# A change to a kernel

A Trainium2 kernel in Tile. Each change is traced through the code before it is run; then its result is given, and at the end why.

## The inputs

From the reference program:

~~~python
kernel_name = 'mk_conv_preact_d2_conv_nchw768_32eb48'
~~~

The reference program's inputs, by name, type and shape:

~~~text
x: float32 [2, 768, 64, 64]
L0_conv_in_proj_w: float32 [1536, 768]
L0_conv_conv_w: float32 [1536, 1, 3, 3]
L0_conv_conv_b: float32 [1536]
L0_conv_x_proj_w: float32 [56, 1536]
L0_conv_dt_w: float32 [1, 1536, 48]
L0_conv_dt_b: float32 [1, 1536]
L0_conv_A_log: float32 [1, 1536, 4]
L0_conv_D_param: float32 [1, 1536]
L0_conv_ln_g: float32 [1536]
L0_conv_ln_b: float32 [1536]
L0_conv_out_proj_w: float32 [768, 1536]
L1_conv_W_qkv: float32 [768, 768]
L1_conv_W_out: float32 [768, 768]
L1_conv_temp: float32 [12, 1]
~~~

## The kernel

This version passes the check below. Lines that stand in the diff are not repeated here, as marked.

~~~python
from contextlib import ExitStack
import concourse.bass as bass
import concourse.tile as tile
from concourse import mybir
from concourse._compat import with_exitstack
F32 = mybir.dt.float32
AF = mybir.ActivationFunctionType
ALU = mybir.AluOpType
AX = mybir.AxisListType
PSUM = bass.MemoryType.PSUM
DRAM = bass.MemoryType.DRAM
P = 128
NB, DM, H, W = 2, 768, 64, 64
L = H * W
DI = 2 * DM
R = DM // 16
NS = 4
RX = R + 2 * NS
KM = DM // P
KI = DI // P
G = 32
GC = DM // G
HEADS = 12
HD = DM // HEADS
EPS = 1e-5
TR = 8
TL = TR * W
NT = H // TR
NI = NB * NT
NQ0 = NI * KI
QL = 512
NQ = L // QL
NBLK = L // P
PC_W, PC_A, PC_D, PC_CB, PC_DB, PC_G, PC_B, PC_N = 0, 9, 13, 14, 15, 16, 17, 18
# ... lines 35 to 42 stand in the diff
XM = XD2 + R
def group_norm_stats(nc, pool, ps_tile, mv, gavg, gsel, mean, rstd):
    def group_average(src, dst):
        pg = ps_tile("pg")
        for k in range(KM):
            nc.tensor.matmul(pg[:G, 0:1], gavg[:, k, :], src[:, k : k + 1], start=(k == 0), stop=(k == KM - 1))
        gs = pool.tile([G, 1], F32, tag="gn_g", name="gs")
        nc.vector.tensor_copy(gs, pg[:G, 0:1])
        pb = ps_tile("pb")
        for k in range(KM):
            nc.tensor.matmul(pb[:, k : k + 1], gsel[:, k, :], gs, start=True, stop=True)
        nc.vector.tensor_copy(dst, pb[:, :KM])
    cm = pool.tile([P, KM], F32, tag="gn_cm", name="cm")
    nc.vector.tensor_copy(cm, mv[:, :, 0])
    group_average(cm, mean)
    d = pool.tile([P, KM], F32, tag="gn_d", name="d")
    nc.vector.tensor_sub(d, cm, mean)
    nc.vector.tensor_mul(d, d, d)
    nc.vector.tensor_add(d, d, mv[:, :, 1])
    var = pool.tile([P, KM], F32, tag="gn_var", name="var")
    group_average(d, var)
    nc.vector.tensor_scalar_add(var, var, EPS)
    sd = pool.tile([P, KM], F32, tag="gn_sd", name="sd")
# ... lines 66 to 78 stand in the diff
    bias_o = wp.tile([P, KM], F32, name="bias_o")
    xscale = [wp.tile([P, KM], F32, name=f"xscale{b}") for b in range(NB)]
    xbias = [wp.tile([P, KM], F32, name=f"xbias{b}") for b in range(NB)]
    xv = [x[b].rearrange("(k p) h w -> p k (h w)", p=P) for b in range(NB)]
# ... lines 83 to 146 stand in the diff
    psC = ctx.enter_context(tc.tile_pool(name="l0_psc", bufs=1, space=PSUM))
    psZ = ctx.enter_context(tc.tile_pool(name="l0_psz", bufs=1, space=PSUM))
# ... lines 149 to 179 stand in the diff
        wis[n] = w
    def load_wo(g):
        r = g % KI
# ... lines 183 to 225 stand in the diff
        for q, j in enumerate(PE_TAPS):
            nc.scalar.activation(dg[:, q, :], ident, AF.Copy, scale=pc[:, c, PC_W + j : PC_W + j + 1])
        dgs[a] = dg
    def taps_pe(a):
        xs, dg = xs_bufs[a % 2], dgs.pop(a)
        acc = psC.tile([P, 512], F32, tag="acc", name=f"acc{a}")
        for q, j in enumerate(PE_TAPS):
            dy, dx = divmod(j, 3)
            nc.tensor.matmul(
                acc, dg[:, q, :], xs[:, dy : dy + TR, dx : dx + W], start=(q == 0), stop=(q == len(PE_TAPS) - 1)
            )
        accs[a] = acc
    def taps_dve(a):
        c = a % KI
        xs, acc = xs_bufs[a % 2], accs.pop(a).rearrange("p (h w) -> p h w", w=W)
        u = slots.tile([P, TL], F32, tag="u", name=f"u{a}")
        us[a] = u
        for j in DVE_TAPS:
            dy, dx = divmod(j, 3)
            dst = u.rearrange("p (h w) -> p h w", w=W) if j == DVE_TAPS[-1] else acc
            nc.vector.scalar_tensor_tensor(
                dst, xs[:, dy : dy + TR, dx : dx + W], pc[:, c, PC_W + j : PC_W + j + 1], acc, ALU.mult, ALU.add
            )
    def silu(a):
        nc.scalar.activation(us[a], us[a], AF.Silu, bias=pc[:, a % KI, PC_CB : PC_CB + 1])
    def x_proj(a):
        i, c, b, t = where(a)
        if c == 0:
            pxs[i] = psX.tile([P, 512], F32, tag="px", name=f"px{i}")
        nc.tensor.matmul(pxs[i][:XM, :], xp_w[:, c, :], us[a], start=(c == 0), stop=(c == KI - 1))
    def x_dbl(i):
        nc.scalar.copy(xd, pxs.pop(i)[:XM, :])
        nc.sync.dma_start(bc_dr[i], xd[R : R + 2 * NS, :])
    def load_bc(i, h):
        nc.sync.dma_start(bc[:, h * NS : (h + 1) * NS, :], bc_dr[i][h * NS : (h + 1) * NS, :].partition_broadcast(P))
    def dt_pair(g):
        pz = psZ.tile([P, 2, 512], F32, tag="pz", name=f"pz{g}")
        for e in range(2):
            r = slice(e * XD2, e * XD2 + R)
            nc.tensor.matmul(pz[:, e, :], dt_w[r, (g % KI) // 2, :], xd[r, :], start=True, stop=True)
        pzs[g] = pz
    def softplus_pair(g):
        pz = pzs.pop(g)
        for e in range(2):
            deltas[g + e] = wk.tile([P, TL], F32, tag="delta", name=f"dl{g + e}", bufs=3)
            nc.scalar.activation(deltas[g + e], pz[:, e, :], AF.Softplus, bias=pc[:, (g + e) % KI, PC_DB : PC_DB + 1])
    def exps(g):
        c = g % KI
        for n in range(NS):
            nc.scalar.activation(das[g % 2][:, n, 1:], deltas[g], AF.Exp, scale=neg_a[:, c, n : n + 1])
    def du(g):
        dus[g] = wk.tile([P, TL], F32, tag="du", name=f"du{g}")
        nc.gpsimd.tensor_mul(dus[g], deltas.pop(g), us[g])
    def sum1(g):
        da = das[g % 2]
        nc.gpsimd.tensor_add(da[:, 0:2, 1:], da[:, 0:2, 1:], da[:, 2:4, 1:])
    def sum2(g):
        da = das[g % 2]
# ... lines 284 to 296 stand in the diff
        i, c, b, t = where(g)
        if t < NT - 1:
            nc.scalar.copy(state[c], s[:, :, TL])
    def tail(g):
        nc.vector.scalar_tensor_tensor(
            us[g], us[g], pc[:, g % KI, PC_D : PC_D + 1], das[g % 2][:, 0, 1:], ALU.mult, ALU.add
        )
    def square(g):
        sqs[g] = wk.tile([P, TL], F32, tag="sq", name=f"sq{g}", bufs=3)
        nc.scalar.activation(sqs[g], us[g], AF.Square)
    def sums_pair(g):
        i, c, b, t = where(g)
        if c == 0:
            sts[i] = psS.tile([P, 512], F32, tag="st", name=f"st{i}")
        st = sts[i]
        for j in range(4):
            e = j % 2
            src = us[g + e] if j < 2 else sqs.pop(g + e)
            nc.tensor.matmul(st[32 * j : 32 * (j + 1), :], ones[:, :32], src, start=(c == 0), stop=(c == KI - 2))
    def norm_sums(i):
        pt = wk.tile([P, TL], F32, tag="sq", name=f"pt{i}", bufs=3)
        nc.scalar.copy(pt, sts.pop(i))
        sqs["pt"] = pt
    def norm_rs(i):
        pt = sqs.pop("pt")
        pm = psZ.tile([P, 2, 512], F32, tag="pz", name=f"pm{i}")
        for e in range(2):
            nc.tensor.matmul(pm[:, e, :], comb[:, e, :], pt, start=True, stop=True)
        mu2 = wk.tile([P, TL], F32, tag="sq", name=f"mu2_{i}", bufs=3)
        nc.scalar.activation(mu2, pm[:, 0, :], AF.Square)
        return pm, mu2
    def norm_rs2(i, pm, mu2):
        nc.vector.scalar_tensor_tensor(mu2, mu2, -1.0, pm[:, 1, :], ALU.mult, ALU.add)
        nc.vector.tensor_scalar_max(mu2, mu2, 0.0)
        nc.scalar.activation(rs, mu2, AF.Ln, bias=eps_c)
        nc.scalar.activation(rs, rs, AF.Exp, scale=-0.5)
    def load_xr(g):
        i, r = (g - BEHIND) // KI, g % KI
        b, t = divmod(i, NT)
        for e in range(2):
            m = 2 * (r // 4) + e
            xr = wk.tile([P, TL], F32, tag="xr", name=f"xr{i}_{m}", bufs=3)
            nc.sync.dma_start(xr, xv[b][:, m, t * TL : (t + 1) * TL])
            xrs[i, m] = xr
    def out_proj(g):
        i, r = (g - BEHIND) // KI, g % KI
        w = wos.pop(g)
        if r % 4 == 0:
            pos[0] = psO.tile([P, 2, 512], F32, tag="po", name=f"po{g}")
        po = pos[0]
        for kk in range(3):
            k = 3 * (r % 4) + kk
            for e in range(2):
                nc.tensor.matmul(
                    po[:, e, :], w[:, kk, e * P : (e + 1) * P], us[i * KI + k], start=(k == 0), stop=(k == KI - 1)
                )
            if r // 4 == 2:
                del us[i * KI + k]
    def out_evict(g):
        po = pos[0]
        for e in range(2):
            o = wk.tile([P, TL], F32, tag="o", name=f"o{g}_{e}")
            nc.vector.tensor_mul(o, po[:, e, :], rs)
            os_[e] = o
    def out_store(g):
        i, r = (g - 1 - BEHIND) // KI, (g - 1) % KI
        b, t = divmod(i, NT)
        for e in range(2):
            m = 2 * (r // 4) + e
            xr = xrs.pop((i, m))
# ... lines 367 to 396 stand in the diff
            if BEHIND <= g + 1 < NQ0 + BEHIND:
# ... lines 398 to 442 stand in the diff
            rs_now = g % KI == 2 and BEHIND < g < NQ0 + BEHIND
            if rs_now:
                pm, mu2 = norm_rs(g // KI - 1)
            if 0 <= g - 1 < NQ0:
                sum1(g - 1)
            if do_b:
                du(g)
            if 0 <= g - 1 < NQ0:
                sum2(g - 1)
            if do_b:
                scan(g)
                if g % KI == KI - 1 and g + 1 < NQ0:
                    load_bc(g // KI + 1, 0)
            if rs_now:
# ... lines 457 to 480 stand in the diff
                x_dbl(g // KI + 1)
            if g % 2 == 0 and 0 <= g - 2 < NQ0:
# ... lines 483 to 491 stand in the diff
    wk = ctx.enter_context(tc.tile_pool(name="l1wk", bufs=2))
    psO = ctx.enter_context(tc.tile_pool(name="l1_pso", bufs=2, space=PSUM))
    psQ = ctx.enter_context(tc.tile_pool(name="l1_psq", bufs=2, space=PSUM))
    psT = ctx.enter_context(tc.tile_pool(name="l1_pst", bufs=2, space=PSUM))
    psB = ctx.enter_context(tc.tile_pool(name="l1_psb", bufs=2, space=PSUM))
    w_qkv = wp.tile([P, KM, DM], F32, name="w_qkv")
    nc.scalar.dma_start(w_qkv, qkvT.rearrange("(k p) m -> p k m", p=P))
    temp = wp.tile([P, KM], F32, name="temp")
    nc.scalar.dma_start(temp, temp_c)
    hmask = wp.tile([P, 2], F32, name="hmask")
# ... lines 502 to 507 stand in the diff
            nc.vector.bn_aggr(mv[:, k, :], stats1[b][:, k, :, :])
        mean = wk.tile([P, KM], F32, tag="mean", name=f"mean1_{b}")
        rstd = wk.tile([P, KM], F32, tag="rstd", name=f"rstd1_{b}")
        group_norm_stats(nc, wk, lambda name: psO.tile([P, 512], F32, tag="pso", name=name), mv, gavg, gsel, mean, rstd)
        ss = wk.tile([P, KM, NQ], F32, tag="ss", name=f"ss{b}")
        return dict(mean=mean, rstd=rstd, ss=ss, w=[[None] * NQ for _ in range(KM)])
    def load_x(b, j):
        xt = xin.tile([P, KM, QL], F32, tag="xt", name=f"x1t{b}_{j}")
        nc.sync.dma_start(xt, x1[b].rearrange("(k p) l -> p k l", p=P)[:, :, j * QL : (j + 1) * QL])
        return xt
    def pass1(b, s, j):
        xt = load_x(b, j)
        for k in range(KM):
            nc.vector.tensor_scalar(
                xt[:, k, :], xt[:, k, :], s["mean"][:, k : k + 1], s["rstd"][:, k : k + 1], ALU.subtract, ALU.mult
            )
        for m in range(KM):
            pq = psQ.tile([P, QL], F32, tag="psq", name=f"pq{b}_{j}_{m}")
            for k in range(KM):
                nc.tensor.matmul(pq, w_qkv[:, k, m * P : (m + 1) * P], xt[:, k, :], start=(k == 0), stop=(k == KM - 1))
            w = slots.tile([P, QL], F32, tag="w", name=f"w{b}_{j}_{m}")
            nc.vector.tensor_copy(w, pq)
            junk = wk.tile([P, QL], F32, tag="sq", name=f"jk{b}_{j}_{m}")
            nc.scalar.activation(junk, w, AF.Square, accum_out=s["ss"][:, m, j : j + 1])
            s["w"][m][j] = w
    def softmax(b, s):
        nrm = wk.tile([P, KM], F32, tag="nrm", name=f"nrm{b}")
        nc.vector.tensor_reduce(nrm, s["ss"], AX.X, ALU.add)
        nc.scalar.activation(nrm, nrm, AF.Sqrt)
        nc.vector.tensor_scalar_max(nrm, nrm, 1e-12)
        nc.vector.reciprocal(nrm, nrm)
        nc.vector.tensor_mul(nrm, nrm, nrm)
        nc.vector.tensor_mul(nrm, nrm, temp)
        gcol = wk.tile([P, KM, 2], F32, tag="gcol", name=f"gcol{b}")
        for e in range(2):
            nc.vector.tensor_scalar_mul(gcol[:, :, e], nrm, hmask[:, e : e + 1])
        pi = wk.tile([P, NBLK, HEADS], F32, tag="pi", name=f"pi{b}", bufs=1)
        nb = QL // P
        for j in range(NQ):
            pl = psT.tile([P, 512], F32, tag="pst", name=f"pl{b}_{j}")
            plv = pl[:, : nb * HEADS].rearrange("p (q h) -> p q h", h=HEADS)
            for m in range(KM):
                w2 = wk.tile([P, QL], F32, tag="sq", name=f"w2{b}_{j}_{m}")
                nc.scalar.activation(w2, s["w"][m][j], AF.Square)
                for q in range(nb):
                    nc.tensor.matmul(
                        plv[:, q, 2 * m : 2 * m + 2], w2[:, q * P : (q + 1) * P], gcol[:, m, :], start=True, stop=True
                    )
            nc.vector.tensor_copy(pi[:, j * nb : (j + 1) * nb, :], plv)
        mx = wk.tile([P, NBLK], F32, tag="mx", name=f"mx{b}")
        bshape = [P, NBLK, HEADS]
        nc.vector.tensor_reduce(mx, pi, AX.X, ALU.max)
        nc.vector.tensor_sub(pi, pi, mx.unsqueeze(2).to_broadcast(bshape))
        nc.scalar.activation(pi, pi, AF.Exp)
        sm = wk.tile([P, NBLK], F32, tag="sm", name=f"sm{b}")
        nc.vector.tensor_reduce(sm, pi, AX.X, ALU.add)
        nc.vector.reciprocal(sm, sm)
        nc.vector.tensor_mul(pi, pi, sm.unsqueeze(2).to_broadcast(bshape))
        ph = wk.tile([P, HEADS], F32, tag="ph", name=f"ph{b}")
        nc.vector.tensor_reduce(ph, pi.rearrange("p q h -> p h q"), AX.X, ALU.add)
        pp = psT.tile([P, 512], F32, tag="pst", name=f"pp{b}")
        nc.tensor.matmul(pp[:, :HEADS], ones, ph, start=True, stop=True)
        ppv = pp[:, :HEADS].rearrange("p (m e) -> p m e", e=2)
        rp = wk.tile([P, KM], F32, tag="rp", name=f"rp{b}")
        for e in range(2):
            h = slice(e * HD, (e + 1) * HD)
            nc.vector.tensor_scalar_add(rp[h, :], ppv[h, :, e], 1e-8)
        nc.vector.reciprocal(rp, rp)
        s["pi"], s["rp"] = pi, rp
        s["dots"] = wk.tile([P, KM, NQ], F32, tag="dots", name=f"dots{b}")
    def pass2(b, s, j):
        nb = QL // P
        pt = psT.tile([P, 512], F32, tag="pst", name=f"pt{b}_{j}")
        for q in range(nb):
            nc.tensor.matmul(pt[:HEADS, q * P : (q + 1) * P], s["pi"][:, j * nb + q, :], ident, start=True, stop=True)
        pit = wk.tile([HEADS, QL], F32, tag="pit", name=f"pit{b}_{j}")
        nc.scalar.copy(pit, pt[:HEADS, :])
        for m in range(KM):
            pb = psB.tile([P, QL], F32, tag="psb", name=f"ppb{b}_{j}_{m}")
            nc.tensor.matmul(pb, esel[:, m, :], pit, start=True, stop=True)
            w = s["w"][m][j]
            v = slots.tile([P, QL], F32, tag="w", name=f"v{b}_{j}_{m}")
            nc.vector.tensor_mul(v, pb, w)
            junk = wk.tile([P, QL], F32, tag="jk2", name=f"jk2{b}_{j}_{m}")
            nc.vector.tensor_tensor_reduce(
                junk, v, w, 1.0, 0.0, ALU.mult, ALU.add, s["dots"][:, m, j : j + 1]
            )
            s["w"][m][j] = v
    def attn(b, s):
        wo = wp.tile([P, KM, DM], F32, tag="w_out", name=f"w_out{b}")
        nc.scalar.dma_start(wo, woutT.rearrange("(k p) m -> p k m", p=P))
        at = wk.tile([P, KM], F32, tag="at", name=f"at{b}")
        nc.vector.tensor_reduce(at, s["dots"], AX.X, ALU.add)
        nc.vector.tensor_mul(at, at, s["rp"])
        nc.vector.tensor_scalar_add(at, at, 1.0)
        nc.vector.reciprocal(at, at)
        nc.vector.tensor_scalar_mul(at, at, -1.0)
        for k in range(KM):
            nc.vector.tensor_scalar_mul(wo[:, k, :], wo[:, k, :], at[:, k : k + 1])
        s["wo"] = wo
    def pass3(b, s, j):
        for m in range(KM):
            xr = wk.tile([P, QL], F32, tag="xr", name=f"xr1_{b}_{j}_{m}", bufs=3)
            nc.sync.dma_start(xr, x1[b][m * P : (m + 1) * P, j * QL : (j + 1) * QL])
            po = psO.tile([P, QL], F32, tag="pso", name=f"po1_{b}_{j}_{m}")
            for k in range(KM):
                nc.tensor.matmul(po, s["wo"][:, k, m * P : (m + 1) * P], s["w"][k][j], start=(k == 0), stop=(k == KM - 1))
            nc.vector.tensor_add(xr, po, xr)
            nc.sync.dma_start(out[b][m * P : (m + 1) * P, j * QL : (j + 1) * QL], xr)
        for m in range(KM):
            s["w"][m][j] = None
    prev = None
    for b in range(NB):
        s = pass1_setup(b)
        for j in range(NQ):
            if prev is not None:
                pass3(b - 1, prev, j)
            pass1(b, s, j)
        softmax(b, s)
        for j in range(NQ):
            pass2(b, s, j)
        attn(b, s)
        prev = s
    for j in range(NQ):
# ... lines 632 to 638 stand in the diff
    dram = ctx.enter_context(tc.tile_pool(name="dram", bufs=1, space=DRAM))
    x1 = [dram.tile([DM, L], F32, name=f"x1_{b}") for b in range(NB)]
    stats1 = [keep.tile([P, KM, NT, 6], F32, name=f"stats1_{b}") for b in range(NB)]
    ident = keep.tile([P, P], F32, name="ident")
# ... lines 643 to 661 stand in the diff
    from concourse.bass_utils import run_bass_kernel_spmd
    a = {k: np.asarray(v) for k, v in inputs.items()}
    def rows(v, n):
        return v.reshape(KI, P, n).transpose(1, 0, 2)
    p0 = "L0_conv_"
    pc = np.concatenate(
        [
            rows(a[p0 + "conv_w"], 9),
            rows(a[p0 + "A_log"], NS),
            rows(a[p0 + "D_param"], 1),
            rows(a[p0 + "conv_b"], 1),
            rows(a[p0 + "dt_b"], 1),
            rows(a[p0 + "ln_g"], 1),
            rows(a[p0 + "ln_b"], 1),
        ],
        axis=2,
    )
    temp_c = np.repeat(a["L1_conv_temp"].reshape(KM, 2), HD, axis=1).T
    ch = np.arange(DM)
    gavg = np.zeros((DM, G), np.float32)
    gavg[ch, ch // GC] = 1.0 / GC
    gsel = np.zeros((G, DM), np.float32)
    gsel[ch // GC, ch] = 1.0
# ... lines 685 to 690 stand in the diff
    esel[ch // HD, ch] = 1.0
    in_wP = a[p0 + "in_proj_w"].T.reshape(KM, P, KI, P).transpose(2, 1, 0, 3)
    xpT = a[p0 + "x_proj_w"].T.reshape(KI, P, RX)
    xp_wP = np.zeros((P, KI, XM), np.float32)
    xp_wP[:, :, :RX] = xpT.transpose(1, 0, 2)
    xp_wP[:, :, XD2:] = xpT[:, :, :R].transpose(1, 0, 2)
    dtT = a[p0 + "dt_w"][0].T.reshape(R, KI // 2, 2, P)
    dt_wP = np.zeros((XM, KI // 2, P), np.float32)
    dt_wP[:R] = dtT[:, :, 0]
    dt_wP[XD2:] = dtT[:, :, 1]
    arrays = {
        "x": a["x"],
        "in_wP": in_wP,
        "xp_wP": xp_wP,
        "dt_wP": dt_wP,
# ... lines 706 to 716 stand in the diff
    }
    arrays = {k: np.ascontiguousarray(v) for k, v in arrays.items()}
    nc = bacc.Bacc("TRN2", target_bir_lowering=False, num_devices=1)
    args = {
        k: nc.dram_tensor(k, v.shape, mybir.dt.from_np(v.dtype), kind="ExternalInput").ap() for k, v in arrays.items()
    }
    out = nc.dram_tensor("out", (NB, DM, H, W), F32, kind="ExternalOutput").ap()
    with tile.TileContext(nc) as tc:
        mamba_then_attention(tc, out=out, **args)
    r = run_bass_kernel_spmd(nc, [arrays], core_ids=[0])
    return r.results[0]["out"]
~~~

## The check

Each version is built for the chip and then run in the instruction-level simulator with its race detector on. The run must end, and the outputs must be finite and agree with the reference within bounds. A version can fail by a data race, a semaphore race, a deadlock, NaN or inf, wrong values, a read of memory that it has not written, or a refusal by the build. The simulator fills memory that was never written with NaN and refuses most reads of bytes that still belong to an earlier tile. Tile gives a tile its slot at its first write; tiles of one tag take their slots in the order in which the code first writes them, while other ready work may be reordered; a deadlock over slots is found when the kernel is built.

## Change 1, to the kernel above

~~~diff
--- before.py
+++ after.py
@@ -35,8 +35,8 @@
 EXPLN_SET = "natural_log_exp_and_others"
 SILU_SET = "silu_and_others"
 SOFTPLUS_SET = "softplus"
-PE_TAPS = (4, 1)
-DVE_TAPS = (0, 2, 3, 5, 6, 7, 8)
+PE_TAPS = (1, 4, 7)
+DVE_TAPS = (0, 2, 3, 5, 6, 8)
 AHEAD = 15
 BEHIND = 12
 XD2 = 64
@@ -66,13 +66,15 @@
     nc.scalar.activation(sd, var, AF.Sqrt)
     nc.vector.reciprocal(rstd, sd)
 @with_exitstack
-def layer0(ctx, tc, nc, consts, x, in_wP, xp_wP, dt_wP, out_wT, pc_in, comb_in, wo_dr, bc_dr, x1, stats1):
-    ident, ones, gavg, gsel, one_c, eps_c = consts
+def layer0(ctx, tc, nc, consts, x, in_wP, xp_wP, dt_wP, out_wT, pc_in, comb_in, pick_in, gavg_in, gsel_in, wo_dr, bc_dr, x1, stats1):
+    ident, ones, eps_c = consts
     wp = ctx.enter_context(tc.tile_pool(name="l0w", bufs=1))
     pc = wp.tile([P, KI, PC_N], F32, name="pc")
     nc.sync.dma_start(pc, pc_in)
     comb = wp.tile([P, 2, P], F32, name="comb")
     nc.sync.dma_start(comb, comb_in)
+    pick = wp.tile([2, P + 1], F32, name="pick")
+    nc.sync.dma_start(pick, pick_in)
     xp_w = wp.tile([P, KI, XM], F32, name="xp_w")
     dt_w = wp.tile([XM, KI // 2, P], F32, name="dt_w")
     neg_a = wp.tile([P, KI, NS], F32, name="neg_a")
@@ -83,64 +85,19 @@
     gp = ctx.enter_context(tc.tile_pool(name="l0gn", bufs=1))
     st_in = [gp.tile([P, KM, L // 512, 6], F32, name="st_in")] * NB
     mv_in = [gp.tile([P, KM, 2], F32, name=f"mv_in{b}") for b in range(NB)]
-    def gn_finish(b, ps_tile):
-        for k in range(KM):
-            nc.vector.bn_aggr(mv_in[b][:, k, :], st_in[b][:, k, :, :])
-        mean = gp.tile([P, KM], F32, name=f"xmean{b}")
-        group_norm_stats(nc, gp, ps_tile, mv_in[b], gavg, gsel, mean, xscale[b])
-        nc.vector.tensor_mul(xbias[b], mean, xscale[b])
-        nc.vector.tensor_scalar_mul(xbias[b], xbias[b], -1.0)
-    with tc.tile_pool(name="l0st", bufs=1) as sp, tc.tile_pool(name="l0st_ps", bufs=1, space=PSUM) as pp:
-        HL = L // 2
-        wg = sp.tile([P, KI, DM], F32, name="wg")
-        for k in range(0, KI, 3):
-            nc.scalar.dma_start(wg[:, k : k + 3, :], out_wT[k * P : (k + 3) * P, :].rearrange("(k p) m -> p k m", p=P))
-        nc.scalar.dma_start(xp_w, xp_wP)
-        nc.scalar.dma_start(dt_w, dt_wP)
-        nc.scalar.activation(neg_a, pc[:, :, PC_A : PC_A + NS], AF.Exp)
-        nc.vector.tensor_scalar_mul(neg_a, neg_a, -1.0)
-        pb = pp.tile([P, 512], F32, tag="b", name="pbo")
-        for m in range(KM):
-            for k in range(KI):
-                nc.tensor.matmul(
-                    pb[:, m : m + 1], wg[:, k, m * P : (m + 1) * P], pc[:, k, PC_B : PC_B + 1], start=(k == 0), stop=(k == KI - 1)
-                )
-        wm = pp.tile([P, 2, 512], F32, tag="m", name="pwm")
-        for k in range(KI):
-            nc.gpsimd.tensor_scalar_mul(wg[:, k, :], wg[:, k, :], pc[:, k, PC_G : PC_G + 1])
-        HM = DM // 2
-        for k in range(KI):
-            for e in range(2):
-                nc.tensor.matmul(wm[:, e, :HM], ones, wg[:, k, e * HM : (e + 1) * HM], start=(k == 0), stop=(k == KI - 1))
-        wmean = sp.tile([P, 2, HM], F32, name="wmean")
-        nc.scalar.mul(wmean, wm[:, :, :HM], 1.0 / DI)
-        for k in range(KI):
-            nc.gpsimd.tensor_sub(wg[:, k, :], wg[:, k, :], wmean.rearrange("p e m -> p (e m)"))
-            nc.scalar.dma_start(
-                wo_dr[:, k // 3, :, k % 3, :].rearrange("q p m -> p q m"), wg[:, k, :].rearrange("p (q m) -> p q m", m=2 * P)
-            )
-        for k in range(KM):
-            for h in range(2):
-                xt = sp.tile([P, HL], F32, tag="xt", name=f"xg{k}_{h}", bufs=6)
-                nc.sync.dma_start(xt, xv[0][:, k, h * HL : (h + 1) * HL])
-                for s in range(HL // 512):
-                    nc.vector.bn_stats(st_in[0][:, k, h * (HL // 512) + s, :], xt[:, s * 512 : (s + 1) * 512])
-        nc.vector.tensor_copy(bias_o, pb[:, :KM])
-        gn_finish(0, lambda name: pp.tile([P, 512], F32, tag="g", name=name, bufs=2))
     xs_bufs = [wp.tile([P, TR + 2, W + 2], F32, name=f"xs{j}") for j in range(2)]
+    carry = [wp.tile([P, 2, W], F32, name=f"carry{c}") for c in range(KI)]
+    state = [wp.tile([P, NS], F32, name=f"state{c}") for c in range(KI)]
+    zst = wp.tile([P, NS], F32, name="zst")
+    nc.gpsimd.memset(zst, 0.0)
     for xs in xs_bufs:
         nc.gpsimd.memset(xs, 0.0)
-    carry = [wp.tile([P, 2, W], F32, name=f"carry{c}") for c in range(KI)]
-    state = [wp.tile([P, NS], F32, name=f"state{c}") for c in range(KI)]
-    bc = wp.tile([P, 2 * NS, TL], F32, name="bc")
-    das = [wp.tile([P, NS, TL + 1], F32, name=f"da{j}") for j in range(2)]
-    for da in das:
-        nc.gpsimd.memset(da[:, :, 0], 0.0)
-    s = wp.tile([P, NS, TL + 1], F32, name="s")
+    for c in range(KI):
+        nc.gpsimd.memset(carry[c][:, 0, :], 0.0)
     xd = wp.tile([XM, TL], F32, name="xd")
     rs = wp.tile([P, TL], F32, name="rs")
     xin = ctx.enter_context(tc.tile_pool(name="l0x", bufs=9))
-    slots = ctx.enter_context(tc.tile_pool(name="l0u", bufs=AHEAD + BEHIND + 8))
+    slots = ctx.enter_context(tc.tile_pool(name="l0u", bufs=AHEAD + BEHIND + 9))
     wst = ctx.enter_context(tc.tile_pool(name="l0s", bufs=5))
     wk = ctx.enter_context(tc.tile_pool(name="l0wk", bufs=2))
     psA = ctx.enter_context(tc.tile_pool(name="l0_psa", bufs=1, space=PSUM))
@@ -149,31 +106,84 @@
     psX = ctx.enter_context(tc.tile_pool(name="l0_psx", bufs=1, space=PSUM))
     psO = ctx.enter_context(tc.tile_pool(name="l0_pso", bufs=1, space=PSUM))
     psS = ctx.enter_context(tc.tile_pool(name="l0_pss", bufs=1, space=PSUM))
+    pieces = {}
+    def gn_load(b, v):
+        k, h = divmod(v, L // 512)
+        if b == 0:
+            pieces[b, v] = slots.tile([P, 512], F32, tag="u", name=f"xg{b}_{v}")
+        else:
+            tag, bufs = (("delta", 3), ("sq", 3), ("o", 2))[v % 8 // 3]
+            pieces[b, v] = wk.tile([P, 512], F32, tag=tag, name=f"xg{b}_{v}", bufs=bufs)
+        nc.sync.dma_start(pieces[b, v], xv[b][:, k, h * 512 : (h + 1) * 512])
+    def gn_piece(b, v):
+        k, h = divmod(v, L // 512)
+        nc.vector.bn_stats(st_in[b][:, k, h, :], pieces.pop((b, v)))
+    def gn_finish(b):
+        for k in range(KM):
+            nc.vector.bn_aggr(mv_in[b][:, k, :], st_in[b][:, k, :, :])
+        gavg = wst.tile([P, KM, G], F32, tag="w", name=f"gavg{b}")
+        nc.sync.dma_start(gavg, gavg_in)
+        gsel = wst.tile([G, KM, P], F32, tag="w", name=f"gsel{b}")
+        nc.sync.dma_start(gsel, gsel_in)
+        mean = gp.tile([P, KM], F32, name=f"xmean{b}")
+        group_norm_stats(
+            nc, gp, lambda name: psZ.tile([P, 512], F32, tag="pz", name=f"{name}{b}"), mv_in[b], gavg, gsel, mean, xscale[b]
+        )
+        nc.vector.tensor_mul(xbias[b], mean, xscale[b])
+        nc.vector.tensor_scalar_mul(xbias[b], xbias[b], -1.0)
+    HM = DM // 2
+    def out_weights_load(sp):
+        wg = sp.tile([P, KI, DM], F32, name="wg")
+        for k in range(0, KI, 3):
+            nc.sync.dma_start(wg[:, k : k + 3, :], out_wT[k * P : (k + 3) * P, :].rearrange("(k p) m -> p k m", p=P))
+        return wg
+    def out_weights(sp, wg):
+        gb = psO.tile([P, 2, 512], F32, tag="po", name="pgb")
+        for e in range(2):
+            for k in range(KI):
+                nc.tensor.matmul(
+                    gb[:2, e, :HM], pc[:, k, PC_G : PC_B + 1], wg[:, k, e * HM : (e + 1) * HM], start=(k == 0), stop=(k == KI - 1)
+                )
+        rows = sp.tile([2, 2, HM], F32, name="gb_rows")
+        nc.scalar.copy(rows, gb[:2, :, :HM])
+        rv = rows.rearrange("r e m -> r (e m)")
+        pb = psS.tile([P, 512], F32, tag="st", name="pbo")
+        for m in range(KM):
+            nc.tensor.matmul(pb[:, m : m + 1], rv[:, m * P : (m + 1) * P], pick[:, P : P + 1], start=True, stop=True)
+        nc.scalar.copy(bias_o, pb[:, :KM])
+        wm = psO.tile([P, 2, 512], F32, tag="po", name="pwm")
+        for e in range(2):
+            nc.tensor.matmul(wm[:, e, :HM], pick[:, :P], rows[:, e, :], start=True, stop=True)
+        wmean = sp.tile([P, 2, HM], F32, name="wmean")
+        nc.scalar.copy(wmean, wm[:, :, :HM])
+        for k in range(KI):
+            nc.gpsimd.tensor_scalar_mul(wg[:, k, :], wg[:, k, :], pc[:, k, PC_G : PC_G + 1])
+            nc.gpsimd.tensor_sub(wg[:, k, :], wg[:, k, :], wmean.rearrange("p e m -> p (e m)"))
+    def out_weights_store(wg, k):
+        nc.sync.dma_start(
+            wo_dr[:, k // 3, :, k % 3, :].rearrange("q p m -> p q m"), wg[:, k, :].rearrange("p (q m) -> p q m", m=2 * P)
+        )
     us, deltas, dus, sqs = {}, {}, {}, {}
     xts, x0s, wis, wos, pas, accs, dgs, pxs, pzs, sts, pos, xrs, os_ = {}, {}, {}, {}, {}, {}, {}, {}, {}, {}, {}, {}, {}
     def where(n):
         i, c = divmod(n, KI)
         return i, c, i // NT, i % NT
-    def x_rows(t):
-        return TR * t + 1, min(TR * (t + 1) + 1, H)
     def load_x(i, k):
         b, t = divmod(i, NT)
-        r0, r1 = x_rows(t)
-        n = (r1 - r0) * W
         xt = xin.tile([P, TL], F32, tag="xt", name=f"xt{i}_{k}")
-        nc.sync.dma_start(xt[:, :n], xv[b][:, k, r0 * W : r1 * W])
+        n = min(TL, L - W - t * TL)
+        nc.sync.dma_start(xt[:, :n], xv[b][:, k, W + t * TL : W + t * TL + n])
+        if n < TL and b + 1 < NB:
+            nc.sync.dma_start(xt[:, n:], xv[b + 1][:, k, : TL - n])
         xts[i, k] = xt
-        if t == 0 and k == 0:
-            x0s[i] = wk.tile([P, KM, W], F32, tag="x0", name=f"x0_{i}", bufs=1)
-            nc.sync.dma_start(x0s[i], xv[b][:, :, :W])
     def norm_x(i, k):
         b, t = divmod(i, NT)
-        r0, r1 = x_rows(t)
-        n = (r1 - r0) * W
-        sc, bi = xscale[b][:, k : k + 1], xbias[b][:, k : k + 1]
-        nc.scalar.activation(xts[i, k][:, :n], xts[i, k][:, :n], AF.Identity, bias=bi, scale=sc)
-        if t == 0:
-            nc.scalar.activation(x0s[i][:, k, :], x0s[i][:, k, :], AF.Identity, bias=bi, scale=sc)
+        n = min(TL, L - W - t * TL)
+        for bb, c in ((b, slice(0, n)), (b + 1, slice(n, TL))):
+            if bb < NB and c.start < TL:
+                nc.scalar.activation(
+                    xts[i, k][:, c], xts[i, k][:, c], AF.Identity, bias=xbias[bb][:, k : k + 1], scale=xscale[bb][:, k : k + 1]
+                )
     def load_wi(n):
         w = wst.tile([P, KM, P], F32, tag="w", name=f"wi{n}")
         nc.sync.dma_start(w, in_wP[n % KI])
@@ -183,43 +193,40 @@
         w = wst.tile([P, 3, 2 * P], F32, tag="w", name=f"wo{g}")
         nc.sync.dma_start(w, wo_dr[r // 4, r % 4])
         wos[g] = w
+    def row0(n):
+        if n == 0:
+            x0s[0] = wk.tile([P, KM, W], F32, tag="xr", name="x0", bufs=3)
+            nc.sync.dma_start(x0s[0], xv[0][:, :, :W])
+            for k in range(KM):
+                nc.scalar.activation(
+                    x0s[0][:, k, :], x0s[0][:, k, :], AF.Identity, bias=xbias[0][:, k : k + 1], scale=xscale[0][:, k : k + 1]
+                )
+        p0 = psZ.tile([P, 512], F32, tag="pz", name=f"pa0_{n}")
+        for k in range(KM):
+            nc.tensor.matmul(p0[:, :W], wis[n][:, k, :], x0s[0][:, k, :], start=(k == 0), stop=(k == KM - 1))
+        nc.scalar.copy(carry[n][:, 1, :], p0[:, :W])
     def in_proj(n):
         i, c, b, t = where(n)
-        r0, r1 = x_rows(t)
+        nn = TL if t < NT - 1 or b + 1 < NB else TL - W
         w = wis.pop(n)
-        xs = xs_bufs[n % 2]
-        if t == 0:
-            p0 = psA.tile([P, 512], F32, tag="psa", name=f"pa0_{n}")
-            for k in range(KM):
-                nc.tensor.matmul(p0[:, :W], w[:, k, :], x0s[i][:, k, :], start=(k == 0), stop=(k == KM - 1))
-            pas[n, 0] = p0
-        pas[n, 1] = (w, xs)
-    def in_proj_evict0(n):
-        i, c, b, t = where(n)
-        w, xs = pas[n, 1]
-        if t == 0:
-            nc.gpsimd.memset(xs[:, 0, :], 0.0)
-            nc.scalar.copy(xs[:, 1, 1 : W + 1], pas.pop((n, 0))[:, :W])
-        else:
-            nc.scalar.copy(xs[:, 0:2, 1 : W + 1], carry[c])
-    def in_proj_main(n):
-        i, c, b, t = where(n)
-        r0, r1 = x_rows(t)
-        nn = (r1 - r0) * W
-        w, xs = pas.pop((n, 1))
         pa = psA.tile([P, 512], F32, tag="psa", name=f"pa{n}")
         for k in range(KM):
             nc.tensor.matmul(pa[:, :nn], w[:, k, :], xts[i, k][:, :nn], start=(k == 0), stop=(k == KM - 1))
-        pas[n] = (pa, xs)
+        pas[n] = pa
     def in_proj_evict(n):
         i, c, b, t = where(n)
-        r0, r1 = x_rows(t)
-        pa, xs = pas.pop(n)
-        nc.scalar.copy(xs[:, 2 : 2 + r1 - r0, 1 : W + 1], pa[:, : (r1 - r0) * W].rearrange("p (h w) -> p h w", w=W))
-        if t == NT - 1:
+        pa = pas.pop(n)
+        xs = xs_bufs[n % 2]
+        nr = TR if t < NT - 1 else TR - 1
+        nc.scalar.copy(xs[:, 0:2, 1 : W + 1], carry[c])
+        nc.scalar.copy(xs[:, 2 : 2 + nr, 1 : W + 1], pa[:, : nr * W].rearrange("p (h w) -> p h w", w=W))
+        if t < NT - 1:
+            nc.scalar.copy(carry[c], pa[:, (TR - 2) * W :].rearrange("p (h w) -> p h w", w=W))
+        else:
             nc.gpsimd.memset(xs[:, TR + 1, :], 0.0)
-        else:
-            nc.scalar.copy(carry[c], pa[:, (TR - 2) * W :].rearrange("p (h w) -> p h w", w=W))
+            if b + 1 < NB:
+                nc.gpsimd.memset(carry[c][:, 0, :], 0.0)
+                nc.scalar.copy(carry[c][:, 1, :], pa[:, (TR - 1) * W :])
     def diag(a):
         c = a % KI
         dg = wk.tile([P, len(PE_TAPS), P], F32, tag="dg", name=f"dg{a}")
@@ -284,13 +291,12 @@
         nc.gpsimd.tensor_add(da[:, 0, 1:], da[:, 0, 1:], da[:, 1, 1:])
     def scan(g):
         i, c, b, t = where(g)
-        if t:
-            nc.vector.tensor_copy(s[:, :, 0], state[c])
-        else:
-            nc.vector.memset(s[:, :, 0], 0.0)
         nc.vector.tensor_mul(s[:, :, 1:], dus.pop(g).unsqueeze(1).to_broadcast([P, NS, TL]), bc[:, :NS, :])
         sf = s.rearrange("p n l -> p (n l)")
         nc.vector.tensor_tensor_scan(sf, das[g % 2].rearrange("p n l -> p (n l)"), sf, 0.0, ALU.mult, ALU.add)
+    def state_in(g):
+        i, c, b, t = where(g)
+        nc.scalar.copy(s[:, :, 0], state[c] if t else zst)
     def times_c(g):
         nc.vector.tensor_mul(das[g % 2][:, :, 1:], s[:, :, 1:], bc[:, NS:, :])
     def state_out(g):
@@ -367,30 +373,25 @@
             nc.vector.scalar_tensor_tensor(xr, os_[e], bias_o[:, m : m + 1], xr, ALU.add, ALU.add)
             nc.vector.bn_stats(stats1[b][:, m, t, :], xr)
             nc.sync.dma_start(x1[b][m * P : (m + 1) * P, t * TL : (t + 1) * TL], xr)
-    stage = [bc[:, :NS, :], bc[:, NS:, :], das[0][:, :, 1:], das[1][:, :, 1:], s[:, :, 1:]]
-    n_stage = 2 * KM
-    def stage_load(v):
-        k, h = divmod(v, 2)
-        nc.sync.dma_start(
-            stage[v % len(stage)], xv[1][:, k, h * (L // 2) : (h + 1) * (L // 2)].rearrange("p (n l) -> p n l", l=512)
-        )
-    def stage_stats(v):
-        k, h = divmod(v, 2)
-        for n in range(NS):
-            nc.vector.bn_stats(st_in[1][:, k, h * NS + n, :], stage[v % len(stage)][:, n, :])
-    C0 = KI * ((AHEAD + 2 + KI - 1) // KI)
+    N_PIECE = KM * (L // 512)
+    PER_STEP = 3
     with tc.manual_schedule():
-        g0 = -AHEAD - 2
+        for v in range(N_PIECE):
+            gn_load(0, v)
+            gn_piece(0, v)
         for k in range(KM):
             load_x(0, k)
         load_wi(0)
+        nc.sync.dma_start(xp_w, xp_wP)
+        nc.sync.dma_start(dt_w, dt_wP)
+        gn_finish(0)
         for k in range(KM):
             norm_x(0, k)
-        xq = [(i, k) for i in range(1, NI) for k in range(KM)]
-        xn = list(xq)
-        loaded = set()
-        for g in range(g0, NQ0 + BEHIND + 1):
+        nc.scalar.activation(neg_a, pc[:, :, PC_A : PC_A + NS], AF.Exp)
+        nc.scalar.mul(neg_a, neg_a, -1.0)
+        def step(g, prep=None):
             a, n = g + AHEAD, g + AHEAD + 2
+            v = n
             do_b, do_c = 0 <= g < NQ0, BEHIND <= g < NQ0 + BEHIND
             if n + 1 < NQ0:
                 load_wi(n + 1)
@@ -398,45 +399,41 @@
                 load_wo(g + 1)
             if do_c and g % 4 == 1:
                 load_xr(g)
-            v = g - g0
-            if v < n_stage:
-                stage_load(v)
+            if n < KI:
+                row0(n)
+            for q in range(v * PER_STEP, min((v + 1) * PER_STEP, N_PIECE)):
+                gn_load(1, q)
+            if g % 2 == 1 and 0 <= g + 1 < NQ0:
+                dt_pair(g + 1)
             if n < NQ0:
                 in_proj(n)
-            if do_c and False:
-                pass
             if BEHIND < g and (g - BEHIND) % 4 == 0:
                 out_evict(g)
             if 0 <= a < NQ0:
                 taps_dve(a)
-            if 0 <= v - 2 < n_stage:
-                stage_stats(v - 2)
-            if v - 2 == n_stage:
-                gn_finish(1, lambda name: psZ.tile([P, 512], F32, tag="pz", name=name))
-            if n < NQ0:
-                in_proj_evict0(n)
-                in_proj_main(n)
-            if g % 2 == 1 and 0 <= g + 1 < NQ0:
-                dt_pair(g + 1)
-            if g % 4 == 1 and 0 < a <= NQ0:
+            for q in range((v - 1) * PER_STEP, min(v * PER_STEP, N_PIECE)):
+                if q >= 0:
+                    gn_piece(1, q)
+            if 0 <= a + 1 < NQ0:
+                diag(a + 1)
+            do_silu = g % 4 == 1 and 0 < a <= NQ0
+            do_soft = g % 2 == 1 and 0 <= g + 1 < NQ0
+            if do_silu:
                 nc.scalar.preload_act_table_set(SILU_SET)
                 for q in range(4):
                     silu(a - 4 + q)
-            if g % 2 == 1 and 0 <= g + 1 < NQ0:
+            if do_soft:
                 nc.scalar.preload_act_table_set(SOFTPLUS_SET)
                 softplus_pair(g + 1)
-            if g % 2 == 1 and (0 <= g + 1 < NQ0 or (g % 4 == 1 and 0 < a <= NQ0)):
+            if do_soft or do_silu:
                 nc.scalar.preload_act_table_set(EXPLN_SET)
             if n < NQ0:
                 in_proj_evict(n)
-            if 0 <= n < NQ0:
                 i, c, b, t = where(n)
                 if i + 1 < NI:
-                    nl = {6: [0], 7: [1], 8: [2], 11: [3, 4, 5]}.get(c, [])
-                    for k in nl:
+                    for k in {6: [0], 7: [1], 8: [2], 11: [3, 4, 5]}.get(c, []):
                         load_x(i + 1, k)
-                    nn = {8: [0], 9: [1], 10: [2], 11: [3, 4, 5]}.get(c, [])
-                    for k in nn:
+                    for k in {8: [0], 9: [1], 10: [2], 11: [3, 4, 5]}.get(c, []):
                         norm_x(i + 1, k)
             if g % KI == 1 and BEHIND < g < NQ0 + BEHIND:
                 norm_sums(g // KI - 1)
@@ -457,24 +454,28 @@
                 norm_rs2(g // KI - 1, pm, mu2)
             if 0 <= g - 1 < NQ0:
                 tail(g - 1)
+            if g == -1:
+                load_bc(0, 0)
+                load_bc(0, 1)
             if 0 <= g + 1 < NQ0:
-                if g == -1:
-                    load_bc(0, 0)
-                    load_bc(0, 1)
                 exps(g + 1)
             if do_b:
                 state_out(g)
+            if 0 <= g - 1 < NQ0:
+                square(g - 1)
+            if do_b:
                 times_c(g)
                 if g % KI == KI - 1 and g + 1 < NQ0:
                     load_bc(g // KI + 1, 1)
-            if 0 <= g - 1 < NQ0:
-                square(g - 1)
+            if 0 <= g + 1 < NQ0:
+                state_in(g + 1)
+            if 0 <= a + 1 < NQ0:
+                taps_pe(a + 1)
             if do_c:
                 out_proj(g)
-            if 0 <= a + 1 < NQ0:
-                diag(a + 1)
-                taps_pe(a + 1)
-            if g % 4 == 1 and 0 < a <= NQ0:
+            if prep:
+                prep()
+            if do_silu:
                 for q in range(4):
                     x_proj(a - 4 + q)
             if g % KI == KI - 2 and 0 <= g // KI + 1 < NI:
@@ -483,9 +484,27 @@
                 sums_pair(g - 2)
             if BEHIND < g and (g - BEHIND) % 4 == 0:
                 out_store(g)
+            if (v - 1) * PER_STEP == N_PIECE:
+                gn_finish(1)
+        with tc.tile_pool(name="l0st", bufs=1) as sp:
+            wg = out_weights_load(sp)
+            for g in range(-AHEAD - 2, -1):
+                step(g, (lambda: out_weights(sp, wg)) if g == -AHEAD + 5 else None)
+                if g >= -AHEAD + 7:
+                    for k in ((g + AHEAD - 7) * 2, (g + AHEAD - 7) * 2 + 1):
+                        if k < KI:
+                            out_weights_store(wg, k)
+        late = ctx.enter_context(tc.tile_pool(name="l0l", bufs=1))
+        bc = late.tile([P, 2 * NS, TL], F32, name="bc")
+        das = [late.tile([P, NS, TL + 1], F32, name=f"da{j}") for j in range(2)]
+        for da in das:
+            nc.gpsimd.memset(da[:, :, 0], 0.0)
+        s = late.tile([P, NS, TL + 1], F32, name="s")
+        for g in range(-1, NQ0 + BEHIND + 1):
+            step(g)
 @with_exitstack
-def layer1(ctx, tc, nc, consts, x1, stats1, qkvT, woutT, temp_c, hmask_in, esel_in, out):
-    ident, ones, gavg, gsel, one_c, eps_c = consts
+def layer1(ctx, tc, nc, consts, x1, stats1, qkvT, woutT, temp_c, gavg_in, gsel_in, hmask_in, esel_in, out):
+    ident, ones, eps_c = consts
     wp = ctx.enter_context(tc.tile_pool(name="l1w", bufs=1))
     slots = ctx.enter_context(tc.tile_pool(name="l1s", bufs=KM * NQ + 4))
     xin = ctx.enter_context(tc.tile_pool(name="l1x", bufs=2))
@@ -502,6 +521,10 @@
     nc.scalar.dma_start(hmask, hmask_in)
     esel = wp.tile([HEADS, KM, P], F32, name="esel")
     nc.scalar.dma_start(esel, esel_in)
+    gavg = wp.tile([P, KM, G], F32, name="gavg")
+    nc.scalar.dma_start(gavg, gavg_in)
+    gsel = wp.tile([G, KM, P], F32, name="gsel")
+    nc.scalar.dma_start(gsel, gsel_in)
     def pass1_setup(b):
         mv = wk.tile([P, KM, 2], F32, tag="mv", name=f"mv1_{b}")
         for k in range(KM):
@@ -632,7 +655,7 @@
         pass3(NB - 1, prev, j)
 @with_exitstack
 def mamba_then_attention(
-    ctx, tc, x, in_wP, xp_wP, dt_wP, out_wT, pc_in, comb_in, qkvT, woutT, temp_c, ident_in, gavg_in, gsel_in, hmask_in, esel_in, out
+    ctx, tc, x, in_wP, xp_wP, dt_wP, out_wT, pc_in, comb_in, pick_in, qkvT, woutT, temp_c, ident_in, gavg_in, gsel_in, hmask_in, esel_in, out
 ):
     nc = tc.nc
     keep = ctx.enter_context(tc.tile_pool(name="keep", bufs=1))
@@ -643,19 +666,13 @@
     nc.sync.dma_start(ident, ident_in)
     ones = keep.tile([P, P], F32, name="ones")
     nc.vector.memset(ones, 1.0)
-    gavg = keep.tile([P, KM, G], F32, name="gavg")
-    nc.sync.dma_start(gavg, gavg_in.rearrange("(k p) g -> p k g", p=P))
-    gsel = keep.tile([G, KM, P], F32, name="gsel")
-    nc.sync.dma_start(gsel, gsel_in)
-    one_c = keep.tile([P, 1], F32, name="one_c")
-    nc.vector.memset(one_c, 1.0)
     eps_c = keep.tile([P, 1], F32, name="eps_c")
     nc.vector.memset(eps_c, EPS)
-    consts = (ident, ones, gavg, gsel, one_c, eps_c)
+    consts = (ident, ones, eps_c)
     wo_dr = dram.tile([KM // 2, KI // 3, P, 3, 2 * P], F32, name="wo_dr")
     bc_dr = [dram.tile([2 * NS, TL], F32, name=f"bc_dr{i}") for i in range(NI)]
-    layer0(tc, nc, consts, x, in_wP, xp_wP, dt_wP, out_wT, pc_in, comb_in, wo_dr, bc_dr, x1, stats1)
-    layer1(tc, nc, consts, x1, stats1, qkvT, woutT, temp_c, hmask_in, esel_in, [out[b].rearrange("c h w -> c (h w)") for b in range(NB)])
+    layer0(tc, nc, consts, x, in_wP, xp_wP, dt_wP, out_wT, pc_in, comb_in, pick_in, gavg_in, gsel_in, wo_dr, bc_dr, x1, stats1)
+    layer1(tc, nc, consts, x1, stats1, qkvT, woutT, temp_c, gavg_in, gsel_in, hmask_in, esel_in, [out[b].rearrange("c h w -> c (h w)") for b in range(NB)])
 def kernel(**inputs):
     import numpy as np
     import concourse.bacc as bacc
@@ -685,6 +702,9 @@
     comb = np.zeros((P, 2, P), np.float32)
     comb[[0, 32], 0, :] = 1.0 / DI
     comb[[64, 96], 1, :] = 1.0 / DI
+    pick = np.zeros((2, P + 1), np.float32)
+    pick[0, :P] = 1.0 / DI
+    pick[1, P] = 1.0
     hmask = np.zeros((P, 2), np.float32)
     hmask[np.arange(P), np.arange(P) // HD] = 1.0
     esel = np.zeros((HEADS, DM), np.float32)
@@ -706,11 +726,12 @@
         "out_wT": a[p0 + "out_proj_w"].T,
         "pc_in": pc,
         "comb_in": comb,
+        "pick_in": pick,
         "qkvT": a["L1_conv_W_qkv"].T,
         "woutT": a["L1_conv_W_out"].T,
         "temp_c": temp_c,
         "ident_in": np.eye(P, dtype=np.float32),
-        "gavg_in": gavg,
+        "gavg_in": gavg.reshape(KM, P, G).transpose(1, 0, 2),
         "gsel_in": gsel.reshape(G, KM, P),
         "hmask_in": hmask,
         "esel_in": esel.reshape(HEADS, KM, P),
~~~

### Trace

1. Hunks in order.
- Taps: `PE_TAPS` has 3 entries and `DVE_TAPS` 6, so `dg` grows to `[P,3,P]`.
- Signature: `pick`, `gavg_in` and `gsel_in` come in; `gavg`, `gsel` and `one_c` leave `consts`.
- Prologue removed. `carry` and `zst` are set up; `bc`, `das` and `s` move to a pool `late`; `l0u` has `AHEAD + BEHIND + 9` slots.
- New: `gn_load`, `gn_piece`, `gn_finish` (tags u, delta, sq, o, w, pz) and `out_weights*` (tags po, st, pool `l0st`).
- `load_x` and `norm_x` straddle batches. `row0` uses tags xr and pz. `in_proj` and its eviction are merged.
- `state_in` runs on ScalarE. The step order changes: `dt_pair`, `diag`, `taps_pe` and `square` move.
- Layer 1 loads its own `gavg` and `gsel`. The host adds `pick` and transposes `gavg`.

2. Taps. The union of (1,4,7) and (0,2,3,5,6,8) is all nine. `DVE_TAPS[-1]` is 8, which writes `u`; the others write `acc`. The first PE tap has `start=(q == 0)` and the last `stop` at q=2. Closed.

3. SBUF bytes per partition, padded to 32.
- keep: 2304+512+512+32 = 3360.
- `l0w`: pc 864, comb 1024, pick 544, xp_w 5376, dt_w 3072, neg_a 192, bias/xscale/xbias 160, xs 2×2656 = 5312, carry 6144, state 384, zst 32, xd and rs 4096; total 27200.
- `l0gn`: 1152+128+64+160 = 1504.
- xin 9×2048 = 18432. Slots 36×2048 = 73728. wst 5×3072 = 15360.
- wk: dg 3072, delta 6144, du 4096, sq 6144, xr 6144, o 4096; total 29696.
- Base: 169280.
- `l0st`: wg 36864, rows 3072, wmean 3072 = 43008, so the peak is 212288.
- `late`: 16384+2×8224+8224 = 41056, so 210336.
The Trainium skill gives 224−16 KiB, about 208 KiB. The margin is about 500 bytes. The same method puts the old version at 212096. It fits, narrowly.

4. PSUM: psA 1, psC 1, psZ 2, psX 1, psO 2, psS 1, total 8 banks. New users take existing tags, so there is no growth.

5. Are u slots enough? `out_proj` at g=20 (i=0, r=8) is the first to finish with us 0..2. `taps_dve(35)` precedes it in step 20, so tiles 0..35 are live: 36 slots, and 15+12+9 = 36. The old 35 is one short by this count. There `taps_pe` came after `out_proj`, so PE could reach `out_proj(20)` while DVE waited for the slot. Now `taps_pe(36)` precedes `out_proj(20)` and needs the single `acc` buffer that `taps_dve(35)` frees, so 35 would close a cycle. The extra slot removes the wait. At g=32, tiles 12..47 are again 36. The 48 startup pieces are each read right after loading and are gone before `u0`.

6. Batch 1 pieces: step v loads batch v before the stats of batch v−1, so six consecutive pieces are live. Batches 2 and 3 are 6,7 (o), 8,9,10 (delta), 11 (sq). Any window inside eight consecutive pieces has at most 3 delta, 3 sq and 2 o, which are the bufs. The last load is at v=15 (45 sq, 46, 47 o), with stats at v=16, g=−1, before `softplus_pair(0)`. Then `(v - 1) * PER_STEP == 48` at v=17, g=0, runs `gn_finish(1)`. Its pz tiles follow `softplus_pair(0)` at g=−1 and precede `dt_pair(2)` at g=1. `xscale[1]` is first needed by `norm_x(7, k)`, at n=80 or later. The shared `st_in` is aggregated for batch 0 before its first rewrite.

7. Convolution rows. Tile t holds image rows 8t+1 to 8t+8, since the load starts at `W + t * TL`. The carry supplies rows 8t−1 and 8t. For t=0, `carry[c][:, 0, :]` is memset and `row0(n)` writes row 0 from `wis[n]` before `in_proj` pops it. For t=3 the carry is `pa[:, 384:]`, rows 31 and 32, right for t=4. For b=0, t=7, n = 448 and the other 64 columns are batch 1's first row, normalised with `xscale[1]`; seven rows go to xs, row 9 is zeroed, and `pa[:, 448:]` becomes `carry[:,1]`. For b=1, t=7, `nn` is 448 and only 448 columns are evicted. No unwritten PSUM is read. The zero side columns come from the first memset.

8. xs order: `taps_dve(a)` reads buffer a%2 before `in_proj_evict(a+2)` writes it. `taps_pe(a+1)` reads the other buffer, evicted a step earlier. `diag(a+1)` precedes `taps_pe(a+1)`; with two dg slots the earlier one is free. xin: six current tiles plus three loaded at c=6,7,8 are nine. The three at c=11 follow `in_proj(11)`.

9. Output weights. `gb[:2, e, :HM]` takes `pc[:, k, PC_G : PC_B + 1]`, M=2: row 0 is the sum of ln_g·W, row 1 of ln_b·W. Each e has its own bank and a complete k loop, so no open group is cleared. `pick[1,P]=1` selects row 1 for `bias_o`; `pick[0,:P]=1/DI` broadcasts the mean of row 0. The columns of `pb` are single matmuls; a later start clears bits, not data, per the Trainium skill's PSUM page. `wm` takes the po slot after `rows` is copied. GpSimd then touches SBUF only. Stores run for g=−8..−3, k=0..11, all before the pool closes and before `load_wo` at g=11. Bytes and layout match.

10. Pool swap: does anything use bc, das or s before `late` exists? The loop under `l0st` ends at g=−2, where `x_dbl(0)` touches only `px0`, xd and `bc_dr`. At g=−1, `load_bc`, `exps(0)` and `state_in(0)` are the first uses. The memsets on reused bytes follow all accesses of wg in program order, and Tile tracks these. Nothing printed shows a pool opened inside `manual_schedule` before; that behaviour rests with the builder.

11. State. `state_in(g+1)` comes after `state_out(g)` and `times_c(g)`; it writes only `s[:, :, 0]`, while `scan(g+1)` writes 1: and then reads all. `das` column 0 stays zero, so each row starts from that value. t=0 takes `zst`, memset beforehand; t>0 takes `state[c]`, written twelve steps earlier. `square(g-1)` still follows `tail(g-1)`.

12. Remaining slots. In wst, wi0, gavg0 and gsel0 are three of five; at g=0, wi18, gavg1 and gsel1 are three. x0 occupies one xr slot until n=11, before `load_xr`. The pz tile of `row0` is copied out in its own step. In sq, the most is sq(g−2), pt and mu2. All of layer 0's loads now sit on SP, but each waits only on work earlier in program order, as the wg stores do on GpSimd's work.

13. Host and names: `gavg.reshape(KM, P, G).transpose(1, 0, 2)` equals the old rearranged view. Layer 1 loads both under their own names before `pass1_setup` uses them. `one_c` has no remaining printed reader.

14. Weighing. No fault was found. The riskiest access is `late` over the bytes of wg with about 500 bytes to spare at the peak, closed by the sum in step 3 and by the last store at g=−3. The slot cycle closes at exactly 36. The forecast is a pass, with residual risk in the space margin and the pool inside the manual schedule.

Verdict before the run: it passes the check (chance of passing: 84 in 100).

### Result

The version passed the check. It also gave the right result on a Trainium2 chip.

## Why change 1 passed

A near version deadlocked:

~~~text
DeadlockException: Deadlock detected!
Tile pg1_1247 (needed by I-1248, InstMatmult from kernel.py::48) is waiting for a slot of tag 'pz' of pool 'l0_psz' (bufs=1); all of that tag's slots are held by pz0_1214.
Tile wi20_1418 (needed by I-1419, InstDMACopy from kernel.py::185) is waiting for a slot of tag 'w' of pool 'l0s' (bufs=5); all of that tag's slots are held by gavg1_1240, gsel1_1242, wi17_1212, wi18_1316, wi19_1354.
If the tiles on a line above must be live at the same time, raise bufs= for their tag or give some of them another tag.
  line 741, in kernel: with tile.TileContext(nc) as tc:
~~~

From that version to this one:

~~~diff
--- before.py
+++ after.py
@@ -110,5 +110,9 @@
     def gn_load(b, v):
         k, h = divmod(v, L // 512)
-        pieces[b, v] = slots.tile([P, 512], F32, tag="u", name=f"xg{b}_{v}")
+        if b == 0:
+            pieces[b, v] = slots.tile([P, 512], F32, tag="u", name=f"xg{b}_{v}")
+        else:
+            tag, bufs = (("delta", 3), ("sq", 3), ("o", 2))[v % 8 // 3]
+            pieces[b, v] = wk.tile([P, 512], F32, tag=tag, name=f"xg{b}_{v}", bufs=bufs)
         nc.sync.dma_start(pieces[b, v], xv[b][:, k, h * 512 : (h + 1) * 512])
     def gn_piece(b, v):
@@ -411,6 +415,4 @@
                 if q >= 0:
                     gn_piece(1, q)
-            if v * PER_STEP == N_PIECE:
-                gn_finish(1)
             if 0 <= a + 1 < NQ0:
                 diag(a + 1)
@@ -483,4 +485,6 @@
             if BEHIND < g and (g - BEHIND) % 4 == 0:
                 out_store(g)
+            if (v - 1) * PER_STEP == N_PIECE:
+                gn_finish(1)
         with tc.tile_pool(name="l0st", bufs=1) as sp:
             wg = out_weights_load(sp)
~~~

The easiest place to break is the single `pz` slot (`l0_psz`, `bufs=1`), which `dt_pair`, `row0`, `norm_rs` and `gn_finish` share. The kernel before the change also ran `gn_finish(1)` on this tag, but at g=-3, before `dt_pair(0)`.

At g=-1, v=16, `dt_pair(0)` fills `pz0`, and only `softplus_pair(0)`, later in that step, empties it. The near version called `gn_finish(1)` between the two, under `v * PER_STEP == N_PIECE`. Its `pg1` needed the slot before the reads that free it had been issued. The message names exactly that: `pg1_1247` waits on tag `pz`, held by `pz0_1214`.

The `wi20` line is likely a consequence: `gavg1` and `gsel1` await the blocked matmuls, and `wi17` to `wi19` await later matmuls on the same engine.

The passing version calls it at the end of the step under `(v - 1) * PER_STEP == N_PIECE`: v=17, g=0. That is after `softplus_pair(0)` and before `dt_pair(2)` at g=1, so the slot is free. The deciding rule comes from the message and the code's order under `tc.manual_schedule()`: a one-slot tag needs its holder's last read placed before the next tile's first write, where that read would otherwise stand on its engine behind work that waits for that write.

The move of batch 1's pieces to other tags is not named by the message; its separate effect is not run.

The trace in hindsight. The forecast was right. Step 6 decided it: it places the `gn_finish(1)` tiles after `softplus_pair(0)` at g=-1 and before `dt_pair(2)` at g=1, the order the near version broke. Step 14 ranked the `late` pool and the 36-slot count as riskiest instead, though step 6 had closed the real hazard.

One count in step 11 is off by one: `state_in(g+1)` runs in step g and reads what `state_out(g-11)` wrote, so the write is eleven steps earlier, not twelve; the order still holds. The recount gives 212288 and 210336 bytes, eight banks and 36 live `u` tiles.

Step 10 rested on unshown builder behaviour for a pool opened inside `manual_schedule`; the result settles that this version builds, and that the space margin holds.

To carry over. When a one-off helper that borrows a `bufs=1` tag is moved into or within a manually scheduled loop, find the loop tile holding that slot at the call's exact step, and check that its last reader is issued before the call.
